# A change to a kernel

A Trainium2 kernel in raw Bass. Each change is traced through the code before it is run; then its result is given, and at the end why.

## The inputs

The reference program's inputs, by name, type and shape:

~~~text
L0_attn_x: float32 [8, 512, 128]
L0_attn_W_qkv: float32 [128, 384]
L0_ffn_gate_weight: float32 [32, 128]
L0_ffn_e_score_correction_bias: float32 [32]
L0_ffn_experts_gate_up: float32 [32, 128, 128]
L0_ffn_experts_down: float32 [32, 128, 64]
L0_ffn_shared_gate_w: float32 [128, 128]
L0_ffn_shared_up_w: float32 [128, 128]
L0_ffn_shared_down_w: float32 [128, 128]
L1_attn_q_w: float32 [128, 128]
L1_attn_q_b: float32 [128]
L1_attn_k_w: float32 [128, 128]
L1_attn_k_b: float32 [128]
L1_attn_v_w: float32 [128, 128]
L1_attn_v_b: float32 [128]
L1_attn_o_w: float32 [128, 128]
L1_attn_o_b: float32 [128]
L1_attn_qn_scale: float32 [128]
L1_attn_kn_scale: float32 [128]
L1_ffn_w_gate: int32 [384, 128]
L1_ffn_w_up: int32 [384, 128]
L1_ffn_w_down: int32 [128, 384]
~~~

## The kernel

This version passes the check below. Parts that the changes do not touch are left out, as marked.

~~~python
import math
from contextlib import ExitStack
import concourse.bass as bass
from concourse import mybir
F32 = mybir.dt.float32
F32R = mybir.dt.float32r
BF16 = mybir.dt.bfloat16
U32 = mybir.dt.uint32
I32 = mybir.dt.int32
ALU = mybir.AluOpType
ACT = mybir.ActivationFunctionType
AX = mybir.AxisListType
P = 128
NB = 8
T = 512
NT = T // P
H = 16
HD = P // H
HG = 4
NG = H // HG
CT = P // HG
PER_O = 2
NO = NG // PER_O
SLOT = CT // PER_O
PARTS = 3
# ... lines 26 to 28 left out
HALF = P // 2
PAIR_DIMS = HD // 2
UN = 2
NU = NG * NT * (HG // UN)
PSLOTS = 4
NE = NG * NT
E = 32
EI = 64
NPAIR = E // 2
FF = NPAIR + 1
TOPG, TOPK, NGRP = 4, 6, 8
ROUTE_SCALE = 2.5
# ... lines 41 to 45 left out
WEIGHT_SCALE = 1.0 / 127.0
S1_N = H * NT
FB = 3
LATE = 8
WARM = (5, 2, 3)
# ... lines 51 to 57 stand in the diff
LOOP_U = 11
LOOP_U1 = 14
V1_AT, RMS_AT, SCALE_AT = 10, 14, 19
FRONT_AT = (16, 21, 24, 28)
FIRST_AT, V_FIRST_AT = (2, 4, 6, 9), 13
FFN_W_AT = range(18, 30)
# ... lines 64 to 70 stand in the diff
def exists(turn, b):
    if not isinstance(b, int):
        return True
# ... lines 74 to 81 stand in the diff
def turn_before(turn, b):
    order = TURNS[:TURNS.index(turn)]
    for back in range(2):
        for t in reversed(order):
            if BANK[t] == BANK[turn] and exists(t, b - back):
                return t, back
# ... lines 88 to 94 left out
def is_first(b):
    return isinstance(b, int) and b == 0
def is_last(b):
    return isinstance(b, int) and b == NB - 1
def layernorm_buffers(ctx, nc, name):
    def sb(n, shape):
        return ctx.enter_context(nc.sbuf_tensor(f"{name}_{n}", shape, F32))
    def sem(n):
        return ctx.enter_context(nc.semaphore(f"{name}_{n}"))
# ... lines 104 to 113 left out
def layernorm_apply(nc, dve, g, ln, b, y):
    X = g["X"]
    dve.wait_ge(ln["pool"], 2 * b + 2)
    for k in range(NT):
        ins = nc.vector.tensor_scalar(X[:, b, k, :], y[:, k, :], ln["mv"][:, k, 0:1], ln["rstd"][:, k:k + 1],
                                      ALU.subtract, ALU.mult)
    ins.then_inc(ln["x_done"], 1)
def layernorm_apply_pool(nc, pool, g, ln, b, y, gate=None):
# ... lines 122 to 127 left out
        nc.gpsimd.tensor_tensor(gate[:, :], g["zero"][:, :], g["zero"][:, :], ALU.add)
    nc.gpsimd.tensor_tensor(g["X"][:, b, :, :], y[:, :, :], ln["rstd"][:, :].unsqueeze(2).broadcast_to(spread),
                            ALU.mult).then_inc(ln["x_done"], 1)
def layernorm_pool(nc, pool, g, ln, b):
    pool.wait_ge(ln["dve"], 2 * NT * (b + 1))
    nc.gpsimd.tensor_tensor(ln["ve"][:, :], ln["mv"][:, :, 1], g["eps"][:, :], ALU.add).then_inc(ln["pool"], 1)
    pool.wait_ge(ln["pool"], 2 * b + 1)
    nc.gpsimd.tensor_tensor(ln["rstd"][:, :], ln["ve"][:, :], g["neg_half"][:, :], ALU.pow).then_inc(ln["pool"], 1)
def v_tiles(flat):
    return flat[:, SLOT:].rearrange("p (k h c) -> p k h c", k=NT, h=H)
# ... lines 138 to 142 left out
def outputs_of(att, n):
    size = PER_O * HG * HD
    return att[:, :, n * size:(n + 1) * size].rearrange("p k (q j c) -> p k j q c", q=PER_O, j=HG)
def divide_outputs(nc, att, n, o, rec, done):
    to, spread = outputs_of(att, n), [P, NT, HG, HD]
    for q in range(PER_O):
        ins = nc.vector.tensor_tensor(to[:, :, :, q, :], o[:, :, :, q, 0:HD],
                                      rec[:, :, :, q].unsqueeze(3).broadcast_to(spread), ALU.mult)
    ins.then_inc(done, 1)
def scale_turned(nc, dve, turned, rec, rows, n, ready, value, rec_done, done):
    parts = turned[:, :].rearrange("p (k q c) -> p k q c", q=PER_O, c=SLOT)
    dve.wait_ge(ready, value)
    nc.vector.tensor_scalar_add(rec[:, :, :], parts[:, :, :, HD], RENORM_EPS).then_inc(rec_done, 1)
# ... lines 156 to 166 left out
def write_first_pairs(sp, scratch, parts, n, done):
    dst = scratch.rearrange("r p t -> p r t")
    for k in range(2):
        src = parts[:, n, 0:2, :] if n == 0 else parts[:, n, 1 + k:2 + k, :].broadcast_to([P, 2, T])
        sp.dma_start(dst[:, 2 * k:2 * k + 2, :], src).then_inc(done, 16)
def write_last_pairs(sp, scratch, parts, n, done):
    dst = scratch.rearrange("r p t -> p r t")
    sp.dma_start(dst[:, 4:6, :], parts[:, n, 0:3:2, :]).then_inc(done, 16)
def write_pairs(sp, scratch, parts, n, done):
    write_first_pairs(sp, scratch, parts, n, done)
    write_last_pairs(sp, scratch, parts, n, done)
def read_pairs(sp, scratch, dst, grp, done, halves=range(2)):
# ... lines 179 to 192 stand in the diff
    eng.wait_ge(split, 3 * k + 3)
    ops.tensor_tensor(parts[:, last, :], rest, parts[:, 1, :], ALU.subtract).then_inc(parts_done, 1)
def walk(eng, units, loop_u=LOOP_U, lead=True):
# ... lines 196 to 198 left out
    with eng.Fori(0, (NB - 2) // 2) as i:
# ... lines 200 to 205 left out
def attention0(outer, nc, g, x_t, w_qkv, select, load_more, more_in, e, m, wide):
    X, ident = g["X"], g["ident"]
    scratch = [[nc.dram_tensor(f"parts_{n}{i}", [PAIRS, P, T], BF16).ap() for i in range(2)] for n in "qk"]
    with ExitStack() as ctx:
        def sb(name, shape, dt=F32):
            return ctx.enter_context(nc.sbuf_tensor("a0_" + name, shape, dt))
        def sem(name):
            return outer.enter_context(nc.semaphore("a0_" + name))
        def at_top(name, shape, at):
            return nc.alloc_sbuf_tensor_at("a0_" + name, shape, F32 if at >= 2 * HH * T * 2 else BF16, offset=wide + at)
        w = sb("w", [P, 3, P])
        xt = [sb(f"xt{i}", [P, T]) for i in range(2)]
        size = HH * T * 2
        qs = [at_top("qs0", [P, HH, T], 0), sb("qs1", [P, HH, T], BF16)]
# ... lines 220 to 232 stand in the diff
        mparts = sb("mparts", [HH * NT * PARTS, P], BF16)
        identb = sb("identb", [P, P], BF16)
        rec, att, ln = e["rec"], e["y"], e["ln0"]
# ... lines 236 to 245 stand in the diff
        first_out = [sem(f"first_out{n}") for n in "qk"]
        first_done, first_high, first_rest, first_mid, first_low = (
            sem("first_" + n) for n in ("done", "high", "rest", "mid", "low"))
        select_in, placed = sem("select_in"), [sem(f"placed{j}") for j in range(PLACED)]
        s1_done, max_done = sem("s1_done"), sem("max_done")
        mt_done, mt_chain, mt_parts, mt_copied = (sem(f"mt_{n}") for n in ("done", "chain", "parts", "copied"))
        s2_done, exp_done, pv_done = sem("s2_done"), sem("exp_done"), sem("pv_done")
        o_taken, ot_done, rec_done, att_done, sum_done = (
            sem(n) for n in ("o_taken", "ot_done", "rec_done", "att_done", "sum_done"))
        S2_C, EXP_C, PV_C, O_C, OT_C, ATT_C = NU, 2, PSLOTS // 2, 1, 2, 1
        PARTS_C, OUT_C, MAX_C, MP_C = 2, 6 * 16, 2 * 16, 2
# ... lines 257 to 262 stand in the diff
            return ps_f[0:HH * NT * PARTS, BANK[f"max{half_no}"], :].bitcast(BF16)[:, 0:P]
# ... lines 264 to 271 stand in the diff
                    write_pairs(sp, scratch[n][p], parts, n, parts_out)
            def first_stacks():
                for n in range(2):
                    sp.wait_ge(first_mid, 2 * n + 2)
                    write_first_pairs(sp, scratch[n][0], parts, n, first_out[n])
                    sp.wait_ge(first_low, 2 * n + 2)
                    write_last_pairs(sp, scratch[n][0], parts, n, first_out[n])
# ... lines 279 to 282 left out
            def ones_rows(i):
                for half in range(2):
                    src = bass.AP(tensor=g["fill"].tensor, offset=0, ap=[[0, PARTS], [1, HH * T]])
                    sp.dma_start(ks[i][HALF * half + QKR:HALF * half + MXR, :, :], src).then_inc(fill_in, 16)
# ... lines 287 to 291 left out
            def max_rows(b, p, half_no):
                sp.wait_ge(mt_copied, 2 * b + half_no + 1)
                for i in range(2):
# ... lines 295 to 303 stand in the diff
                    stack(b + 1, 1 - p, NG - 1, True)
                if qk_on:
                    parts_to_dram(b + 2, p)
                if fore:
                    max_rows(b + 1, 1 - p, 0)
                if qk_on:
# ... lines 310 to 324 stand in the diff
            sp.wait_ge(parts_out, 2 * OUT_C + OUT_C)
            for grp in range(NG - 1):
# ... lines 327 to 335 left out
        @block.scalar
        def _(act):
# ... lines 338 to 349 stand in the diff
            def take_max(b, half_no):
                k = 2 * b + half_no
                act.wait_ge(max_in, MAX_C * k + MAX_C)
                take(mparts[:, :], turned_max(half_no), mt_done, k + 1, mt_copied)
            def units(b, p, u0, u1, qk_on, fore, back, tail):
                for u in range(u0, u1):
                    if back:
                        act.wait_ge(s2_done, NU * b + u + 1 + S2_C)
                        if u % 2 == 0:
                            act.wait_ge(pv_done, NE * b + u // 2 - PSLOTS // 2 + 1 + PV_C)
                        nc.scalar.activation(prob[:, u % PSLOTS, :, :], ps_s[:, u % 2, :, :], ACT.Exp,
                                             scale=float(P) ** -0.5).then_inc(exp_done, 1)
                    for second in range(2):
# ... lines 363 to 384 stand in the diff
                    nc.scalar.activation(parts[:, n, 2 * n, in_half(i)], ps_s[:, n, i, 0:T // 2],
                                         ACT.Copy).then_inc(first_high, 1)
                for i in range(2):
                    act.wait_ge(first_rest, 2 * n + i + 1)
                    nc.scalar.activation(parts[:, n, 1, in_half(i)], rest[:, n, in_half(i)],
                                         ACT.Copy).then_inc(first_mid, 1)
            for k, (n, j) in enumerate(((0, 0), (0, 1), (1, 1))):
                act.wait_ge(first_done, 4 + (1, 3, 4)[k])
# ... lines 393 to 398 stand in the diff
        @block.tensor
        def _(pe):
            pe.sem_inc(s2_done, S2_C)
            pe.sem_inc(pv_done, PV_C)
            pe.sem_inc(ot_done, OT_C)
            def warm_up(count):
                columns = identb[:, :].unsqueeze(1).broadcast_to([P, NT, P])
# ... lines 406 to 408 left out
            warm_up(WARM[0])
            pe.wait_ge(w_in, 16)
# ... lines 411 to 426 stand in the diff
                    pe.wait_ge(placed[h // 2], 2)
                if n % (S1_N // NG) == 0:
                    pe.wait_ge(stack_in[h // HG], 64 * (b + 1))
                nc.tensor.matmul(ps_f[:, bank, :], stack_rows(qs[p], h, QKR)[:, qt * P:(qt + 1) * P],
                                 stack_rows(ks[p], h, QKR), start=True, stop=True).then_inc(s1_done, 1)
            def free_bank(b, t):
                before = turn_before(t, b)
                if before is None:
                    return
# ... lines 436 to 445 stand in the diff
                    pe.wait_ge(att_done, NO * (b - 1) + (int(t[1]) + 1) % NO + ATT_C)
            def take_turn(b, p, t, qk_on, fore, back, tail):
                if isinstance(t, int):
                    if back if t < LATE else fore:
# ... lines 450 to 463 stand in the diff
                        turn_max(b, 0)
                elif t == "max1":
                    if back:
                        free_bank(b, t)
                        turn_max(b - 1, 1)
                elif t == "o1":
                    if tail:
                        free_bank(b, t)
                        turn_o(b - 2, NO - 1)
                elif back:
# ... lines 474 to 477 left out
                    else:
                        free_bank(b, t)
                    turn_o(b - 1, int(t[1]))
            def s2(b, p, u):
# ... lines 482 to 487 stand in the diff
                for i in range(UN):
                    h = grp * HG + pair * UN + i
                    mm = nc.tensor.matmul(ps_s[:, u % 2, i, :], stack_rows(ks[p], h, MXR)[:, kt * P:(kt + 1) * P],
                                          stack_rows(qs[p], h, MXR), start=True, stop=True)
                mm.then_inc(s2_done, 1)
            def pv(b, p, e):
                grp, kt = e // NT, e % NT
                if e == 0:
                    pe.wait_ge(v_taken, b + 1)
# ... lines 497 to 510 left out
            def units(b, p, u0, u1, qk_on, fore, back, tail):
                for u in range(u0, u1):
                    if back:
                        s2(b, p, u)
                    for second in range(2):
                        if second and u % 2 and (back if u > 1 else tail):
                            if u > 1:
                                pv(b, p, u // 2 - 1)
                            else:
# ... lines 520 to 526 stand in the diff
                            pe.wait_ge(max_done, S1_N * NB)
                            pe.wait_ge(mt_copied, 2 * NB)
                            pe.wait_ge(att_done, NO * b + ATT_C)
                        if u == X_AT0[NB - 2]:
                            pe.wait_ge(ln["x_done"], NB)
                        front.tensor(pe, u)
            pe.wait_ge(xt_in[0], 16)
            for n in range(2):
# ... lines 535 to 542 stand in the diff
            pe.wait_ge(first_rest, 4)
            for j in range(PLACED):
                for n in range(2):
# ... lines 546 to 548 left out
                    for k, a in enumerate((2 * n, 1, 2 - 2 * n)):
                        mm = nc.tensor.matmul(ps_s[0:HALF + QKR, n, j, :], sel[:, n, a, j, :], parts[:, n, a, :],
# ... lines 551 to 557 left out
        def _(dve):
            dve.sem_inc(max_in, MAX_C)
            dve.sem_inc(ln["x_done"], 1)
            dve.sem_inc(att_done, ATT_C)
            dve.wait_ge(g["consts_in"], 16)
            nc.vector.tensor_copy(identb[:, :], ident[:, :]).then_inc(cleared, 1)
            for i in range(2):
                nc.vector.memset(v_tiles(va[i])[:, :, :, HD + 1:CT], 0.0)
                nc.vector.memset(va[i][:, 0:SLOT], 0.0).then_inc(cleared, 1)
                nc.vector.memset(v_tiles(va[i])[:, :, :, HD:HD + 1], 1.0).then_inc(cleared, 1)
# ... lines 568 to 575 left out
            def divide(b, n):
# ... lines 577 to 581 left out
                nc.vector.reciprocal(rec[:, :, :, :], o[:, :, :, :, HD]).then_inc(rec_done, 1)
# ... lines 583 to 587 left out
            def units(b, p, u0, u1, qk_on, fore, back, tail):
                for u in range(u0, u1):
                    for second in range(2):
                        for t in turns_of(u, second):
# ... lines 592 to 597 left out
                            if isinstance(t, int) and (back if t < LATE else fore):
                                reduce_max(*score_of(t, b), BANK[t])
                    if is_last(b):
                        front.vector(dve, u)
            for n in range(2):
                for i in range(2):
                    dve.wait_ge(first_high, 2 * n + i + 1)
                    nc.vector.tensor_tensor(rest[:, n, in_half(i)], ps_s[:, n, i, 0:T // 2],
                                            parts[:, n, 2 * n, in_half(i)], ALU.subtract).then_inc(first_rest, 1)
                for i in range(2):
# ... lines 608 to 615 stand in the diff
        @block.gpsimd
        def _(pool):
            pool.sem_inc(parts_done, 2 + PARTS_C)
            pool.sem_inc(parts_out, 2 * OUT_C)
            pool.sem_inc(split, 6)
            pool.sem_inc(mt_parts, MP_C)
            def split_max(b, half_no):
                k = 2 * b + half_no
                src = nmax[:, half_no, :, :]
                zero = g["zero"][:, :].unsqueeze(2).broadcast_to(list(mrest.shape))
                pool.wait_ge(mt_done, k)
                pool.wait_ge(max_done, S1_N * b + S1_N // 2 * (half_no + 1))
                nc.gpsimd.tensor_tensor(msplit[:, :, 0, :], src, zero, ALU.add).then_inc(mt_chain, 1)
                pool.wait_ge(mt_chain, 3 * k + 1)
                nc.gpsimd.tensor_tensor(mrest[:, :, :], src, msplit[:, :, 0, :], ALU.subtract).then_inc(mt_chain, 1)
                pool.wait_ge(mt_chain, 3 * k + 2)
                nc.gpsimd.tensor_tensor(msplit[:, :, 1, :], mrest[:, :, :], zero, ALU.add).then_inc(mt_chain, 1)
# ... lines 633 to 635 left out
            def add_x(b):
                pool.wait_ge(att_done, NO * (b + 1) + ATT_C)
                nc.gpsimd.tensor_tensor(att[:, :, :], att[:, :, :], X[:, b, :, :], ALU.add).then_inc(sum_done, 1)
            def split_qk(b, n):
                if isinstance(b, int) and b == 1:
# ... lines 641 to 649 stand in the diff
                if u0 == 0 and is_first(b):
                    front.split_weight(pool, 0)
                if u0 == 0 and tail:
                    add_x(b - 1)
                    layernorm_pool(nc, pool, g, ln, b - 1)
                    layernorm_apply_pool(nc, pool, g, ln, b - 1, att, pool_gate)
                if u1 == NU and qk_on:
                    split_qk(b + 2, 0)
                    split_qk(b + 2, 1)
# ... lines 659 to 669 stand in the diff
                        front.split_weight(pool, 5)
                if u1 == NU and is_last(b):
                    front.gpsimd(pool)
# ... lines 673 to 679 left out
class Front:
    def __init__(self, nc, g, m, ps_x, ps_l, xt):
        self.nc, self.g, self.m, self.ps_x, self.ps_l, self.xt = nc, g, m, ps_x, ps_l, xt
# ... lines 683 to 706 left out
    def scalar(self, act, u):
        if u == EXP_AT:
            act.wait_ge(self.m["l_taken"], 2)
            logits = self.g["exp_logits"][:, 0:2 * NT, :]
            self.nc.scalar.activation(logits, logits, ACT.Exp, scale=-1.0).then_inc(self.m["exp_done"], 1)
    def scalar_end(self, act):
        act.wait_ge(self.m["l_taken"], NB - 1)
        logits = self.g["exp_logits"][:, 2 * NT:(NB - 1) * NT, :]
        self.nc.scalar.activation(logits, logits, ACT.Exp, scale=-1.0).then_inc(self.m["exp_done"], 1)
# ... lines 716 to 747 left out
            nc.vector.tensor_copy(m["ct"][:, :], self.ps_x[0:E, :]).then_inc(m["ct_taken"], 1)
# ... lines 749 to 753 left out
    def gpsimd(self, pool):
        nc, m = self.nc, self.m
        for i, b in enumerate(X_POOL):
            xt = self.xt[b % 2][:, :]
# ... lines 758 to 762 left out
    def split_weight(self, pool, k):
        nc, m, n = self.nc, self.m, k // 2
        raw, hi, lo = (m[name][n][:, :, :] for name in ("raw", "hi", "lo"))
        if k % 2 == 0:
            zero = self.g["zero"][:, :].unsqueeze(2).broadcast_to([P, FF, P])
# ... lines 768 to 778 left out
class FirstOutput:
# ... lines 780 to 818 left out
    def vector(self, dve, ps, j):
        nc, e, m, rec, att = self.nc, self.e, self.m, self.rec, self.att
        last = NO * NB - 1
# ... lines 822 to 846 left out
def attention1_early(ctx, nc, first, wide):
    def sem(name):
        return ctx.enter_context(nc.semaphore("a1_" + name))
# ... lines 850 to 875 left out
PARTS_C, OUT_C, R_C, FN = 2, 6 * 16, 1, 4
# ... lines 877 to 880 left out
def rotary_product(nc, turned, ps, bias, cos, sin, third):
    if third == 0:
        return nc.vector.scalar_tensor_tensor(turned[:, 0, :], ps, bias, cos[:, :], ALU.add, ALU.mult)
    to, src = ((0, HALF), (HALF, 0))[third - 1]
    return nc.vector.scalar_tensor_tensor(turned[to:to + HALF, 1, :], ps[src:src + HALF, :], bias[src:src + HALF, :],
                                          sin[src:src + HALF, :], ALU.add, ALU.mult)
def rotary_products(nc, turned, ps, bias, cos, sin, taken):
    for third in range(3):
        ins = rotary_product(nc, turned, ps, bias, cos, sin, third)
    ins.then_inc(taken, 1)
class Head:
# ... lines 892 to 917 left out
    def scalar(self, act, k):
# ... lines 919 to 925 left out
        for n in range(2):
            hi = 2 * n
# ... lines 928 to 933 left out
    def vector_first(self, dve, k):
# ... lines 935 to 939 left out
        for n in range(2):
            hi, lo = 2 * n, 2 - 2 * n
            if k - 1 - HEAD_QK[n] in range(3):
# ... lines 943 to 946 left out
                ins = rotary_product(nc, turned, self.ps_t, c["bqk"][:, n:n + 1], c["cos"], c["sin"], third)
# ... lines 948 to 951 left out
                nc.vector.tensor_tensor(e["qk"][:, n, :], turned[:, 0, :], turned[:, 1, :],
                                        ALU.add).then_inc(e["rope_done"], 1)
# ... lines 954 to 957 left out
                nc.vector.tensor_tensor(e["rest"][:, :], e["qk"][:, n, :], e["parts"][:, n, hi, :],
                                        ALU.subtract).then_inc(e["head"][n], 1)
            if k == HEAD_PARTS[n] + 2:
                dve.wait_ge(e["head"][n], 3)
                nc.vector.tensor_tensor(e["parts"][:, n, lo, :], e["rest"][:, :], e["parts"][:, n, 1, :],
                                        ALU.subtract).then_inc(e["parts_done"], 1)
# ... lines 964 to 1019 left out
def read_weights(sp, m, row, j):
    for i in range(2):
        src = m["r"]["weights"][bass.ds(row + i, 1), :].broadcast_to([EI, T])
# ... lines 1023 to 1032 left out
def attention1(ctx, nc, g, c, e, xh, xl, ff):
    X, ident = g["X"], g["ident"]
    with ExitStack() as inner:
        def sb(name, shape, dt=F32):
            return ctx.enter_context(nc.sbuf_tensor("a1_" + name, shape, dt))
        def sem(name):
            return ctx.enter_context(nc.semaphore("a1_" + name))
        w, bqk, norm_scale, vb, ob, cos, sin = (c[n] for n in ATT1_SHAPES)
        xb, xr, ms, rr, xrh, xrl, wh, wl, turned, qk, rest, parts = (
# ... lines 1042 to 1045 left out
        xt = [e["xt0"], sb("xt1", [P, T])]
        qs = [e["qs0"], sb("qs1", [P, HH, T], BF16)]
        ks = [e["ks0"], sb("ks1", [P, HH, T], BF16)]
        va = [sb(f"va{i}", [P, SLOT + NT * H * CT]) for i in range(2)]
        prob = sb("prob", [P, PSLOTS, UN, T])
# ... lines 1051 to 1053 left out
        ps_s = inner.enter_context(nc.psum_tensor("a1_ps_s", [P, 2, UN, T], F32))
        ps_f = inner.enter_context(nc.psum_tensor("a1_ps_f", [P, 2, T], F32))
        ps_o = inner.enter_context(nc.psum_tensor("a1_ps_o", [P, T], F32))
        ps_t = inner.enter_context(nc.psum_tensor("a1_ps_t", [P, NT, P], F32))
        x_step, x_pow, xr_done, xrh_done, f_done, f_taken, rope_done, split, parts_done, parts_out, stack_in = (
            e[n] for n in ("x_step", "x_pow", "xr_done", "xrh_done", "f_done", "f_taken", "rope_done", "split",
                           "parts_done", "parts_out", "stack_in"))
        cleared, v_done, v_taken = sem("cleared"), sem("v_done"), sem("v_taken")
# ... lines 1062 to 1104 left out
            def v_product(b, p):
                pe.wait_ge(f_taken, FN * (b + 1))
                for kt in range(NT):
                    mm = nc.tensor.matmul(ps_f[:, 1, kt * P:(kt + 1) * P], xt[p][:, kt * P:(kt + 1) * P],
                                          w[:, 2, :], start=True, stop=True)
                mm.then_inc(v_done, 1)
# ... lines 1111 to 1230 left out
            def take_v(b, p):
                if not isinstance(b, int) or b >= 2:
                    dve.wait_ge(pv_done, NE * (b - 1) + PV_C)
                if isinstance(b, int) and b < 2:
                    dve.wait_ge(cleared, 2 * b + 2)
                dve.wait_ge(v_done, b + 1)
                nc.vector.tensor_tensor(v_tiles(va[p])[:, :, :, 0:HD],
                                        ps_f[:, 1, :].rearrange("p (k h d) -> p k h d", k=NT, h=H),
                                        vb[:, :].rearrange("p (h d) -> p h d", h=H).unsqueeze(1).broadcast_to(
                                            [P, NT, H, HD]), ALU.add).then_inc(v_taken, 1)
# ... lines 1241 to 1343 left out
        last = NO * NB - 1
# ... lines 1345 to 1385 left out
    def sb(name, shape):
        return ctx.enter_context(nc.sbuf_tensor("g_" + name, shape, F32))
    def sem(name):
        return ctx.enter_context(nc.semaphore(name))
    return {"X": sb("X", [P, NB, NT, P]), "ident": sb("ident", [P, P]), "eps": sb("eps", [P, NT]),
            "neg_half": sb("neg_half", [P, NT]), "zero": sb("zero", [P, 1]), "x": x, "fill": fill, "ident_in": ident_in,
            "x_in": sem("x_in"), "x_out": sem("x_out"), "consts_in": sem("consts_in"), "consts": sem("consts")}
# ... lines 1393 to 1404 left out
    def sb(name, shape, dt=F32):
        return ctx.enter_context(nc.sbuf_tensor("r_" + name, shape, dt))
# ... lines 1407 to 1435 left out
        ins = v.tensor_scalar(e1[:, :, :], g["exp_logits"][:, bass.ds(b * NT, NT), :], 1.0, None, ALU.add)
    elif k == 1:
        ins = v.reciprocal(score[:, :, :], e1[:, :, :])
    elif k == 2:
        ins = v.tensor_tensor(sfc[:, :, :], score[:, :, :], g["bias"][:, :].unsqueeze(1).broadcast_to([P, NT, E]),
                              ALU.add)
    elif k == 3:
        ins = v.tensor_reduce(r["gmax"][:, :, :], sfc[:, :, :].rearrange(groups, g=NGRP), AX.X, ALU.max)
    elif k == 4:
        ins = largest(r["gmax"])
    elif k == 5:
        ins = v.tensor_copy(r["gneed"][:, :, 0:TOPG], r["top"][:, :, 0:TOPG])
    elif k == 6:
        ins = take_out(r["gleft"], r["gneed"], r["gmax"])
    elif k == 7:
        sfc_g = sfc[:, :, :].rearrange(groups, g=NGRP)
        ins = v.scalar_tensor_tensor(sfc_g, r["gleft"][:, :, :].unsqueeze(3).broadcast_to([P, NT, NGRP, E // NGRP]),
                                     TAKEN, sfc_g, ALU.is_equal, ALU.mult)
    elif k == 8:
        ins = largest(sfc)
    elif k == 9:
        ins = v.tensor_copy(r["need"][:, :, 0:TOPK], r["top"][:, :, 0:TOPK])
    elif k == 10:
        ins = take_out(r["left"], r["need"], sfc)
    elif k == 11:
        ins = v.scalar_tensor_tensor(score[:, :, :], r["left"][:, :, :], TAKEN, score[:, :, :], ALU.is_equal, ALU.mult)
    elif k == 12:
        ins = v.tensor_reduce(den[:, :], score[:, :, :], AX.X, ALU.add)
    elif k == 13:
        ins = v.tensor_scalar_add(den[:, :], den[:, :], 1e-20)
    elif k == 14:
        ins = v.reciprocal(den[:, :], den[:, :])
    elif k == 15:
        ins = v.scalar_tensor_tensor(score[:, :, :], score[:, :, :], ROUTE_SCALE,
                                     den[:, :].unsqueeze(2).broadcast_to([P, NT, E]), ALU.mult, ALU.mult)
    ins.then_inc(vec, 1)
def feed_forward(nc, g, name, n_un, xh, xl, wg, wu, wd, m, first, after):
    with ExitStack() as ctx:
        def sb(n, shape, dt=F32):
            return ctx.enter_context(nc.sbuf_tensor(f"{name}_{n}", shape, dt))
        def sem(n):
            return ctx.enter_context(nc.semaphore(f"{name}_{n}"))
# ... lines 1478 to 1516 left out
        bank = lambda j: j % RG
# ... lines 1518 to 1579 left out
        def _(pe):
            pe.sem_inc(d_done, C)
            def product(dst, w, x_parts, j):
                hi, lo = x_parts
# ... lines 1584 to 1609 left out
            def turn(b):
# ... lines 1611 to 1779 left out
                pool.sem_inc(head.e["parts_done"], PARTS_C)
                pool.sem_inc(head.e["parts_out"], OUT_C)
                pool.sem_inc(head.e["split"], 6)
            walk(pool, step)
def last_stage(nc, g, last, prepared, xh, xl, wg, wu, wd, out):
    with ExitStack() as ctx:
        def sb(n, shape, dt=F32):
            return ctx.enter_context(nc.sbuf_tensor("ff_" + n, shape, dt))
        def sem(n):
            return ctx.enter_context(nc.semaphore("ff_" + n))
        X = g["X"]
# ... lines 1791 to 1798 left out
        ps = ctx.enter_context(nc.psum_tensor("ff_ps", [P, 8, T], F32))
# ... lines 1800 to 1821 left out
        def _(pe):
# ... lines 1823 to 1851 left out
            def turn(b):
# ... lines 1853 to 1895 left out
        def _(dve):
# ... lines 1897 to 1910 left out
            def apply_last():
                b = NB - 1
                dve.wait_ge(ln_last["pool"], 2)
                for k in range(NT):
                    ins = nc.vector.tensor_scalar(X[:, b, k, :], tiles(b)[:, k, :], ln_last["mv"][:, k, 0:1],
# ... lines 1916 to 1951 left out
def prepare_ffn_weights(nc, dve, ff, w, n):
    done = ff["done"]
    _, ints, hi, lo = ff["weights"][n // 4]
    if n:
        dve.wait_ge(done, n)
    if n % 4 == 0:
        ins = nc.vector.tensor_copy(w, ints[:, :, :])
    elif n % 4 == 1:
        ins = nc.vector.tensor_scalar(w, w, WEIGHT_SCALE, None, ALU.mult)
    elif n % 4 == 2:
        ins = nc.vector.tensor_copy(hi[:, :, :], w)
    else:
        ins = nc.vector.tensor_tensor(lo[:, :, :], w, hi[:, :, :], ALU.subtract)
    ins.then_inc(done, 1)
def program(nc, ident, fill, x, x_t, w_qkv, select, gate_t, bias, wg, wu, wd, w1, b1, v_b, o_b, qn, kn, cos, sin,
            fg, fu, fd, out):
    with ExitStack() as ctx:
        g = shared(ctx, nc, x, ident, fill)
        c1 = {n: ctx.enter_context(nc.sbuf_tensor("a1_" + n, shape, F32)) for n, shape in ATT1_SHAPES.items()}
        c1_in = ctx.enter_context(nc.semaphore("a1_in"))
        wide = nc.sbuf_usable_end // 32 * 32 - 2 * NB * T * 4 - SLOT * 4
        raw_at = nc.sbuf_base
        raw = [ctx.enter_context(nc.sbuf_tensor(f"moe_w{n}", [P, FF, P], F32)) for n in "gud"]
# ... lines 1975 to 1977 left out
        with ExitStack() as part:
            def sb(name, shape, dt=F32, ctx=part):
                return ctx.enter_context(nc.sbuf_tensor(name, shape, dt))
# ... lines 1981 to 1988 stand in the diff
                                for i, n in enumerate("hl"))
            for name in ("w_split", "x_turned", "x_copied", "x_hi", "x_free", "x_split", "l_done", "l_taken", "exp_done",
                         "ct_turned", "ct_taken", "c_out"):
                m[name] = sem(name)
            m["cw"] = nc.alloc_sbuf_tensor_at("moe_cw", [P, RC, T], F32, offset=wide - RC * T * 4)
            m["cw_in"] = [sem(f"cw_in{i}") for i in range(RC)]
            moe_in = sem("in")
            def load_moe(sp):
                for dst, src, done in zip(raw, (wg, wu, wd), m["w_in"]):
                    sp.dma_start(dst[:, :, :], src).then_inc(done, 16)
                sp.dma_start(m["gate"][:, :], gate_t).then_inc(moe_in, 16)
                sp.dma_start(g["bias"][:, :], bass.AP(tensor=bias.tensor, offset=0,
                                                      ap=[[0, P], [1, E]])).then_inc(moe_in, 16)
            def load_attention1(sp):
                for dst, src in ((c1["w"][:, :, :], w1), (c1["bqk"][:, :], b1), (c1["cos"][:, :], cos),
# ... lines 2004 to 2007 left out
                    sp.dma_start(dst, src).then_inc(c1_in, 16)
# ... lines 2009 to 2017 left out
            first = attention0(part, nc, g, x_t, w_qkv, select, load_more, all_in, early, m, wide)
            feed_forward(nc, g, "moe", FF, m["xh"], m["xl"], *zip(m["hi"], m["lo"]), m, first, (early, c1))
        with ExitStack() as part:
            def sb(name, shape, dt=F32):
                return part.enter_context(nc.sbuf_tensor(name, shape, dt))
            shape = [P, NH3, P]
            ff = {"in": part.enter_context(nc.semaphore("ff_in")), "done": part.enter_context(nc.semaphore("ff_done")),
# ... lines 2025 to 2027 left out
            last = attention1(part, nc, g, c1, early, xh, xl, ff)
# ... lines 2029 to 2094 left out
~~~

## The check

Each version is built for the chip and then run in the instruction-level simulator with its race detector on. The run must end, and the outputs must be finite and agree with the reference within bounds. A version can fail by a data race, a semaphore race, a deadlock, NaN or inf, wrong values, a read of memory that it has not written, or a refusal by the build. The simulator fills memory that was never written with NaN and refuses most reads of bytes that still belong to an earlier tile.

## Change 1, to the kernel above

~~~diff
--- before.py
+++ after.py
@@ -51,7 +51,10 @@
 PLACED = 2
 RC, CW_EARLY = 8, 3
 HH = H // 2
-V_AT, Q_AT, K_AT = 16, 25, 33
+V_AT = 16
+EARLY = [("q", 1), ("k", 1), ("v", 0), ("v", 1)] + [(name, b) for b in range(2, NB) for name in "qkv"]
+EARLY_U = 5
+EARLY_BANKS = 4
 MT_AT = (47, 11)
 OT_AT = (46, 9)
 STATS_AT = 16
@@ -64,7 +67,7 @@
 OUT_AT, SCALED_AT, PROJECT_AT, NORM1_AT, X_AT = 2, (2, 20), (2, 6), 9, 13
 ATT1_SHAPES = {"w": [P, 3 + NO, P], "bqk": [P, 2], "norm_scale": [P, 2], "vb": [P, P], "ob": [P, P], "cos": [P, T],
                "sin": [P, T]}
-GUEST_AT = {"v": V_AT, "q": Q_AT, "k": K_AT, "max0": MT_AT[0], "max1": MT_AT[1],
+GUEST_AT = {"max0": MT_AT[0], "max1": MT_AT[1],
             "o0": OT_AT[0], "o1": OT_AT[1]}
 TURNS = [t for n in range(S1_N) for t in [g for g, at in GUEST_AT.items() if at == n] + [n]]
 BANK = {t: i % FB for i, t in enumerate(TURNS)}
@@ -74,8 +77,7 @@
     if isinstance(turn, int):
         first, last = (1, NB) if turn < LATE else (0, NB - 1)
     else:
-        first, last = {"q": (0, NB - 2), "k": (0, NB - 2), "v": (0, NB - 1), "max0": (0, NB - 1),
-                       "o1": (2, NB)}.get(turn, (1, NB))
+        first, last = {"max0": (0, NB - 1), "o1": (2, NB)}.get(turn, (1, NB))
     return first <= b <= last
 def score_of(turn, b):
     return (b, turn + S1_N - LATE) if turn < LATE else (b + 1, turn - LATE)
@@ -179,14 +181,18 @@
     for i in halves:
         src = bass.AP(tensor=scratch.tensor, offset=(i * HH + 2 * grp) * T, ap=[[H * T, QKR], [1, 2 * T]])
         sp.dma_start(dst[HALF * i:HALF * i + QKR, 2 * grp:2 * grp + 2, :], src).then_inc(done, 16)
-def split_in_parts(eng, ops, src, rest, parts, k, split, parts_done, zero=None):
+def split_in_parts(eng, ops, src, rest, parts, k, split, parts_done, zero=None, gate=None):
     first, last = (0, 2) if k % 2 == 0 else (2, 0)
     def copy(dst, a):
         if zero is None:
             return ops.tensor_copy(dst, a)
         return ops.tensor_tensor(dst, a, zero, ALU.add)
+    if gate is not None:
+        ops.tensor_tensor(gate[:, 0:1], zero[:, 0:1], zero[:, 0:1], ALU.add)
     copy(parts[:, first, :], src).then_inc(split, 1)
     eng.wait_ge(split, 3 * k + 1)
+    if gate is not None:
+        ops.tensor_tensor(gate[:, 1:2], zero[:, 0:1], zero[:, 0:1], ALU.add)
     ops.tensor_tensor(rest, src, parts[:, first, :], ALU.subtract).then_inc(split, 1)
     eng.wait_ge(split, 3 * k + 2)
     copy(parts[:, 1, :], rest).then_inc(split, 1)
@@ -220,13 +226,13 @@
         ks = [at_top("ks0", [P, HH, T], size), sb("ks1", [P, HH, T], BF16)]
         v_size = SLOT + NT * H * CT
         va = [at_top("va0", [P, v_size], 2 * size), sb("va1", [P, v_size])]
-        qk, rest = (at_top(name, [P, 2, T], 2 * size + v_size * 4 + i * 2 * T * 4) for i, name in enumerate(("qk", "rest")))
+        rest = at_top("rest", [P, 2, T], 2 * size + v_size * 4 + 2 * T * 4)
         parts = e["parts0"]
         prob = sb("prob", [P, PSLOTS, UN, T])
         osb = [sb("osb0", [P, T]), e["dsb"]]
         sel = prob[:, PSLOTS - 1, :, :].rearrange("p i t -> p (i t)").bitcast(BF16)[:, 0:2 * PARTS * PLACED * (HALF + QKR)]
         sel = sel.rearrange("p (n a j m) -> p n a j m", n=2, a=PARTS, j=PLACED)
-        pool_gate = sb("pool_gate", [P, 1])
+        pool_gate, qk_gate = sb("pool_gate", [P, 1]), sb("qk_gate", [P, 4])
         nmax = sb("nmax", [P, 2, 2, HH * NT // 2])
         mrest = sb("mrest", [P, 2, HH * NT // 2])
         msplit = sb("msplit", [P, 2, PARTS, HH * NT // 2], BF16)
@@ -236,10 +242,9 @@
         ps_s = ctx.enter_context(nc.psum_tensor("a0_ps_s", [P, 2, UN, T], F32))
         ps_f = ctx.enter_context(nc.psum_tensor("a0_ps_f", [P, FB, T], F32))
         ps_o = ctx.enter_context(nc.psum_tensor("a0_ps_o", [P, T], F32))
-        w_in, x_in, xt_in = sem("w_in"), g["x_in"], [sem(f"xt_in{i}") for i in range(2)]
+        w_in, x_in, xt_in = sem("w_in"), g["x_in"], [sem(f"xt_in{i}") for i in range(NB // 2 + 1)]
         cleared = sem("cleared")
-        q_done, k_done, v_done = sem("q_done"), sem("k_done"), sem("v_done")
-        q_taken, k_taken, v_taken = sem("q_taken"), sem("k_taken"), sem("v_taken")
+        early_done, early_taken, v_taken = sem("early_done"), sem("early_taken"), sem("v_taken")
         split, parts_done = sem("split"), sem("parts_done")
         parts_out, fill_in, max_in = sem("parts_out"), sem("fill_in"), sem("max_in")
         stack_in = [sem(f"stack_in{i}") for i in range(NG)]
@@ -257,6 +262,10 @@
         def out_bank(b, n):
             return 0 if is_last(b) else BANK[f"o{n}"]
         front = Front(nc, g, m, ps_f[:, 1, :], ps_f[:, 2, :], xt)
+        def early_x(b):
+            return xt[b][:, :] if b < 2 else prob[:, (b - 2) // UN, (b - 2) % UN, :]
+        def early_bank(j):
+            return ps_s[:, j % EARLY_BANKS // UN, j % UN, :]
         def in_half(i):
             return slice(i * T // 2, (i + 1) * T // 2)
         def turned_max(half_no):
@@ -264,8 +273,11 @@
         block = g["block"]
         @block.sync
         def _(sp):
-            def load_xt(b, p):
-                sp.dma_start(xt[p][:, :], x_t[:, bass.ds(b * T, T)]).then_inc(xt_in[p], 16)
+            def load_xt(b):
+                sp.dma_start(xt[b][:, :], x_t[:, b * T:(b + 1) * T]).then_inc(xt_in[b], 16)
+            def load_two(b):
+                sp.dma_start(prob[:, b // 2 - 1, :, :].rearrange("p i t -> p (i t)"),
+                             x_t[:, b * T:(b + 2) * T]).then_inc(xt_in[b // 2 + 1], 16)
             def parts_to_dram(b, p):
                 for n in range(2):
                     sp.wait_ge(parts_done, 2 * b + n + 1 + PARTS_C)
@@ -295,9 +307,6 @@
                     sp.dma_start(qs[p][HALF * i + QKR:HALF * i + MXR, half_no * HH // 2:(half_no + 1) * HH // 2, :],
                                  mparts[i * PARTS * HH * NT // 2:(i + 1) * PARTS * HH * NT // 2, :]).then_inc(max_in, 16)
             def step(b, p, qk_on, fore, back):
-                if qk_on:
-                    sp.wait_ge(v_done, b + 1)
-                    load_xt(b + 2, p)
                 if back:
                     max_rows(b, p, 1)
                 if fore and back:
@@ -310,15 +319,18 @@
                     sp.wait_ge(parts_out, OUT_C * (b + 3) + OUT_C)
                     for grp in range(NG - 1):
                         stack(b + 2, p, grp, True)
-            load_xt(0, 0)
+            load_xt(0)
             sp.dma_start(w[:, :, :], w_qkv.rearrange("d (a c) -> d a c", a=3)).then_inc(w_in, 16)
             sp.dma_start(sel, select.rearrange("d (n a j m) -> d n a j m", n=2, a=PARTS, j=PLACED)).then_inc(select_in, 16)
-            load_xt(1, 1)
+            load_xt(1)
             ones_rows(1)
+            load_two(2)
             first_stacks()
             for j in range(PLACED):
                 sp.wait_ge(placed[j], 2)
             ones_rows(0)
+            load_two(4)
+            load_two(6)
             sp.dma_start(X[:, :, :, :], g["x"].rearrange("b (k p) d -> p b k d", p=P)).then_inc(x_in, 16)
             parts_to_dram(1, 1)
             max_rows(0, 0, 0)
@@ -338,12 +350,21 @@
             def take(dst, src, ready, value, done):
                 act.wait_ge(ready, value)
                 nc.scalar.activation(dst, src, ACT.Copy).then_inc(done, 1)
-            def take_v(b, p):
-                take(v_tiles(va[p])[:, :, :, 0:HD],
-                     ps_f[:, BANK["v"], :].rearrange("p (k h d) -> p k h d", k=NT, h=H), v_done, b + 1, v_taken)
-            def take_qk(b, n):
-                act.wait_ge(parts_done, 2 * b + n - 1 + PARTS_C)
-                take(qk[:, n, :], ps_f[:, BANK["qk"[n]], :], (q_done, k_done)[n], b + 1, (q_taken, k_taken)[n])
+            def head_tiles(tile):
+                return tile.rearrange("p (k h d) -> p k h d", k=NT, h=H)
+            def place_v(b, p):
+                nc.scalar.activation(v_tiles(va[p])[:, :, :, 0:HD], head_tiles(m["early_v"][:, b - 2, :]),
+                                     ACT.Copy).then_inc(v_taken, 1)
+            def take_early(j):
+                name, b = EARLY[j]
+                act.wait_ge(early_done, j + 1)
+                if name == "v" and b < 2:
+                    ins = nc.scalar.activation(v_tiles(va[b])[:, :, :, 0:HD], head_tiles(early_bank(j)), ACT.Copy)
+                elif name == "v":
+                    ins = nc.scalar.activation(m["early_v"][:, b - 2, :], early_bank(j), ACT.Copy)
+                else:
+                    ins = nc.scalar.activation(m["early_qk"][:, b - 1, "qk".index(name), :], early_bank(j), ACT.Copy)
+                ins.then_inc(early_taken, 1)
             def take_o(b, n):
                 act.wait_ge(ot_done, NO * b + n - 1 + OT_C)
                 take(osb[n][:, :], ps_o[:, :], pv_done, NE * b + PER_O * NT * (n + 1) + PV_C, o_taken)
@@ -363,22 +384,20 @@
                         if second and u % 16 == 1 and (back if u > 16 else tail):
                             take_o(*((b, u // 16 - 1) if u > 16 else (b - 1, NO - 1)))
                         for t in turns_of(u, second):
-                            if fore and t == "v":
-                                take_v(b + 1, 1 - p)
-                            if qk_on and t == "q":
-                                take_qk(b + 2, 0)
-                            if qk_on and t == "k":
-                                take_qk(b + 2, 1)
+                            if fore and back and t == V_AT and not is_first(b):
+                                place_v(b + 1, 1 - p)
                             if fore and t == "max0":
                                 take_max(b + 1, 0)
                             if back and t == "max1":
                                 take_max(b, 1)
+                    if not back and u - EARLY_U in range(len(EARLY)):
+                        take_early(u - EARLY_U)
                     if is_last(b):
                         front.scalar(act, u)
             act.sem_inc(exp_done, EXP_C)
             act.sem_inc(o_taken, O_C)
             act.wait_ge(g["consts"], 3)
-            nc.scalar.activation(prob[:, 0, 0, 0:1], g["zero"][:, :], ACT.Exp)
+            nc.scalar.activation(prob[:, PSLOTS - 1, UN - 1, T - 1:T], g["zero"][:, :], ACT.Exp)
             for n in range(2):
                 for i in range(2):
                     act.wait_ge(first_done, 2 * n + i + 1)
@@ -393,6 +412,7 @@
                 nc.scalar.activation((qs, ks)[n][0][0:HALF + QKR, j, :], ps_s[0:HALF + QKR, n, j, :],
                                      ACT.Copy).then_inc(placed[j], 1)
             act.wait_ge(cleared, 5)
+            act.sem_inc(v_taken, 2)
             walk(act, units)
             front.scalar_end(act)
             take_o(NB - 1, NO - 1)
@@ -411,16 +431,21 @@
             def turn_max(b, half_no):
                 pe.wait_ge(mt_parts, 2 * b + half_no + 1 + MP_C)
                 nc.tensor.transpose(turned_max(half_no), msplit[:, :, :, :], identb[:, :]).then_inc(mt_done, 1)
-            def v_product(b, p):
-                pe.wait_ge(xt_in[p], 8 * (b - p) + 16)
-                for kt in range(NT):
-                    mm = nc.tensor.matmul(ps_f[:, BANK["v"], kt * P:(kt + 1) * P], xt[p][:, kt * P:(kt + 1) * P],
-                                          w[:, 2, :], start=True, stop=True)
-                mm.then_inc(v_done, 1)
-            def qk_product(b, p, n):
-                pe.wait_ge(xt_in[p], 8 * (b - p) + 16)
-                nc.tensor.matmul(ps_f[:, BANK["qk"[n]], :], w[:, n, :], xt[p][:, :], start=True,
-                                 stop=True).then_inc((q_done, k_done)[n], 1)
+            def early_product(j):
+                name, b = EARLY[j]
+                if b == 1 or b % 2 == 0:
+                    pe.wait_ge(xt_in[b if b < 2 else b // 2 + 1], 16)
+                if j < EARLY_BANKS:
+                    pe.wait_ge(placed[j % UN], 2)
+                else:
+                    pe.wait_ge(early_taken, j - EARLY_BANKS + 1)
+                if name == "v":
+                    for kt in range(NT):
+                        mm = nc.tensor.matmul(early_bank(j)[:, kt * P:(kt + 1) * P], early_x(b)[:, kt * P:(kt + 1) * P],
+                                              w[:, 2, :], start=True, stop=True)
+                else:
+                    mm = nc.tensor.matmul(early_bank(j), w[:, "qk".index(name), :], early_x(b), start=True, stop=True)
+                mm.then_inc(early_done, 1)
             def s1(b, p, n, bank):
                 h, qt = s1_place(n)
                 if is_first(b) and n in range(0, PLACED * 2 * NT, 2 * NT):
@@ -436,10 +461,6 @@
                 t, b = before[0], b - before[1]
                 if isinstance(t, int):
                     pe.wait_ge(max_done, S1_N * b + t - LATE + 1)
-                elif t in "qk":
-                    pe.wait_ge(q_taken if t == "q" else k_taken, b + 2)
-                elif t == "v":
-                    pe.wait_ge(v_taken, b + 1)
                 elif t in ("max0", "max1"):
                     pe.wait_ge(mt_copied, 2 * b + (t == "max0"))
                 else:
@@ -450,14 +471,6 @@
                         free_bank(b, t)
                         score_b, n = score_of(t, b - 1)
                         s1(score_b, 1 - p if t < LATE else p, n, BANK[t])
-                elif t == "v":
-                    if fore:
-                        free_bank(b, t)
-                        v_product(b, p)
-                elif t in "qk":
-                    if qk_on:
-                        free_bank(b, t)
-                        qk_product(b + 1, 1 - p, "qk".index(t))
                 elif t == "max0":
                     if fore:
                         free_bank(b, t)
@@ -482,6 +495,7 @@
                 grp, kt, pair = u // (2 * NT), u // 2 % NT, u % 2
                 if is_first(b) and u == 0:
                     pe.wait_ge(fill_in, 4 * 16)
+                    pe.wait_ge(early_taken, len(EARLY))
                 if u in (0, NU // 2):
                     pe.wait_ge(max_in, MAX_C * (2 * b + u // (NU // 2) + 1) + MAX_C)
                 pe.wait_ge(exp_done, NU * b + u - 1 + EXP_C)
@@ -520,7 +534,9 @@
                                 pv(b - 1, 1 - p, NE - 1)
                         for t in turns_of(u, second):
                             take_turn(b + 1, 1 - p, t, qk_on, fore, back, tail)
-                    if not back and 2 * u >= LATE:
+                    if not back and u - EARLY_U in range(len(EARLY)):
+                        early_product(u - EARLY_U)
+                    elif not back and 2 * u >= LATE:
                         warm_up(WARM[2])
                     if is_last(b):
                         if u == X_AT0[0]:
@@ -535,8 +551,6 @@
                 for i in range(2):
                     nc.tensor.matmul(ps_s[:, n, i, 0:T // 2], w[:, n, :], xt[0][:, in_half(i)], start=True,
                                      stop=True).then_inc(first_done, 1)
-            pe.sem_inc(q_done, 1)
-            pe.sem_inc(k_done, 1)
             pe.sem_inc(stack_in[0], 64)
             warm_up(WARM[1])
             pe.wait_ge(select_in, 16)
@@ -608,8 +622,6 @@
                     dve.wait_ge(first_mid, 2 * n + i + 1)
                     nc.vector.tensor_tensor(parts[:, n, 2 - 2 * n, in_half(i)], rest[:, n, in_half(i)],
                                             parts[:, n, 1, in_half(i)], ALU.subtract).then_inc(first_low, 1)
-            dve.sem_inc(q_taken, 1)
-            dve.sem_inc(k_taken, 1)
             dve.wait_ge(first_done, 4 + 2)
             nc.vector.tensor_copy(ks[0][0:HALF + QKR, 0, :], ps_s[0:HALF + QKR, 1, 0, :]).then_inc(placed[0], 1)
             walk(dve, units)
@@ -641,9 +653,10 @@
                     pool.wait_ge(first_out[0], OUT_C // 2)
                     pool.wait_ge(first_out[1], OUT_C // 2)
                 pool.wait_ge(parts_out, OUT_C * b + OUT_C)
-                pool.wait_ge((q_taken, k_taken)[n], b + 1)
-                split_in_parts(pool, nc.gpsimd, qk[:, n, :], rest[:, n, :], parts[:, n, :, :], 2 * b + n, split,
-                               parts_done, g["zero"][:, :].broadcast_to([P, T]))
+                if isinstance(b, int) and b == 1:
+                    pool.wait_ge(early_taken, n + 1)
+                split_in_parts(pool, nc.gpsimd, m["early_qk"][:, b - 1, n, :], rest[:, n, :], parts[:, n, :, :], 2 * b + n, split,
+                               parts_done, g["zero"][:, :].broadcast_to([P, T]), qk_gate[:, 2 * n:2 * n + 2])
             def units(b, p, u0, u1, qk_on, fore, back, tail):
                 if u0 == 0 and back:
                     split_max(b, 1)
@@ -659,11 +672,13 @@
                 if u1 == NU and fore:
                     if isinstance(b, int) and b == NB - 2:
                         pool.wait_ge(ln["x_done"], NB - 1)
+                        pool.wait_ge(v_taken, NB)
                         front.split_weight(pool, 1)
                         front.split_weight(pool, 2)
                     split_max(b + 1, 0)
                     if isinstance(b, int) and b < 0:
                         pool.wait_ge(x_in, 16)
+                        pool.wait_ge(early_taken, len(EARLY))
                     if isinstance(b, int) and b == NB - 2:
                         front.split_weight(pool, 3)
                         front.split_weight(pool, 4)
@@ -1981,8 +1996,13 @@
             def sem(name):
                 return part.enter_context(nc.semaphore("moe_" + name))
             g["bias"], g["exp_logits"] = sb("moe_bias", [P, E]), sb("moe_exp", [P, NB * NT, E])
-            m = {"raw": raw, "gate": sb("router_gate", [P, E]), "mark": sb("moe_mark", [P, 1]), "ct": sb("moe_ct", [E, T]),
-                 "hi": [sb(f"moe_whi{n}", [P, FF, P], F32R) for n in "gud"],
+            gate, mark, ct = sb("router_gate", [P, E]), sb("moe_mark", [P, 1]), sb("moe_ct", [E, T])
+            first_hi = sb("moe_whig", [P, FF, P], F32R)
+            early_at = nc.sbuf_base
+            m = {"raw": raw, "gate": gate, "mark": mark, "ct": ct,
+                 "early_qk": nc.alloc_sbuf_tensor_at("a0_early_qk", [P, NB - 1, 2, T], F32, offset=early_at),
+                 "early_v": nc.alloc_sbuf_tensor_at("a0_early_v", [P, NB - 2, T], F32, offset=early_at + (NB - 1) * 2 * T * 4),
+                 "hi": [first_hi] + [sb(f"moe_whi{n}", [P, FF, P], F32R) for n in "ud"],
                  "lo": [sb(f"moe_wlo{n}", [P, FF, P], F32R) for n in "gud"],
                  "r": router_buffers(part, nc, g), "w_in": [sem(f"w_in{n}") for n in "gud"]}
             m["xh"], m["xl"] = (nc.alloc_sbuf_tensor_at(f"moe_x{n}", [P, NB, T], F32R, offset=wide + i * NB * T * 4)
~~~

### Trace

1. Hunks in order.
- Constants: `Q_AT`, `K_AT` go; `EARLY` has 4 + 6·3 = 22 entries, `EARLY_U`=5, `EARLY_BANKS`=4.
- `GUEST_AT`, `exists`, `free_bank`, `take_turn`: v, q, k leave the ps_f rotation.
- `split_in_parts`: two dummy Pool writes to `qk_gate`.
- Buffers: `qk` goes, `rest` keeps its address, `qk_gate` is new, `xt_in` has 5 semaphores, `early_done`/`early_taken` replace five.
- SP: per-step `load_xt` and its `v_done` wait go; `load_two` fills prob slots 0 to 2.
- ACT: `take_early`, `place_v`, dummy Exp moved, `sem_inc(v_taken, 2)`.
- PE: `early_product`; s2 waits for 22 takes. DVE: two sem_incs go.
- Pool: reads `early_qk`; waits on `early_taken` and `v_taken`.
- `program`: `early_qk`, `early_v` overlay the hi/lo weights after `first_hi`.

2. Loads. `load_two(2)`, (4), (6) write prob slots 0, 1, 2 and raise xt_in[2], [3], [4]. `early_x(b)` for b=2 is slot 0,0; for 5 slot 1,1; for 7 slot 2,1. Waits: b=1 on xt_in[1]; 0, 2, 4, 6 on xt_in[0], [2], [3], [4]; odd blocks follow their pair. Each semaphore takes one DMA and is awaited at 16, so no partial count is mixed.

3. Does the moved Exp hit `sel`? `sel` lies in slot 3 from byte 0 and takes 12·(64+QKR)·2 bytes; with QKR at most 64 that is 3072. The dummy writes byte 4092. Slot 0, its old place, now receives a DMA, so the move was needed.

4. PSUM. j=0..3 use ps_s (0,0), (0,1), (1,0), (1,1). Earlier readers are the placement copies of (n,j), counted by `placed[j]` to 2, with the DVE copy of (1,0) in placed[0]. `pe.wait_ge(placed[j % UN], 2)` covers each bank. For j=4 the wait is early_taken 1, the take of j=0; for j=21 it is 18, the take of j=17, and 21%4=17%4=1. Then s2 at b=0, u=0 waits for 22. No PE write meets an ACT read in one bank.

5. Who runs the 22 units? The lead trip has `back` false, u=5..26, inside 0..31. PE and ACT use the same range. Could they block? At u=23 PE does max0, which needs Pool's `split_max(0,0)`. Pool first does `split_qk(1, n)`, needing early_taken 1 and 2, supplied at u=5, 6. Its wait for 22 stands after `split_max`, so it does not hold up the mt_parts that PE needs. ACT's `take_max` at u=23 needs only that transpose. SP's `parts_to_dram(1,1)` needs the same two takes, which now come earlier than turn 25 did. No cycle appears.

6. Prob reuse: PE reads prob in the early products; ACT's first Exp waits for s2_done, and s2 stands behind early_taken 22, each after its early_done. Slot 0 is free before Exp writes it.

7. v_taken starts at 2 before va[0], va[1] are filled. Does pv(0) pass too soon? It does pass its own wait, but PE has already waited for early_taken 22 in s2(0,0), including j=2, 3. The values are in. Block b≥2 needs b+1, and `place_v(b)` makes 2+(b-1)=b+1. All increments are ACT's.

8. `place_v` carries no wait of its own. It writes va[1-p] for b+1, the buffer pv(b-1) reads. The old v_done ordered this through PE. Trace ACT at b=1: at u=1, second, `take_o(0, 1)` waits pv_done at 0+2·4·2+PV_C=16+PV_C, all pv of block 0; turn 16 comes at u=8 if two turns fall in a unit (`turns_of` is unseen; `2 * u >= LATE` agrees). For b=6 the same wait is 96+PV_C, all of block 5. That `take_o` closes the overwrite.

9. Can `place_v(1)` happen with index -1 in the dynamic loop? `is_first` sees only integers. `LOOP_U`=11 and u=8 mean b=0 reaches turn 16 before the rotated loop, if the unseen walk splits there; three double trips then place 2..7 with early_v indices 0..5, within NB-2=6. The body of `walk` is left out, so this rests on the constant. ACT reading its own early_v writes is ordered through early_taken, PE and s2_done.

10. early_qk index b-1: split_qk(1) reads 0 and split_qk(7) reads 6, of 7. For b≥2 Pool has waited for 22. The read is elementwise fp32 in SBUF, legal on Pool; `zero[:, 0:1]` is [P,1] and each written column of `gate` is [P,1]. The gate columns are read by nobody.

11. Removed q_taken also ordered scratch reuse: parts of b+2 overwrite block b's DRAM. Now Pool at trip b first runs `split_max(b, 1)`, waiting max_done 64(b+1). Those scores follow the stack_in waits of all groups, so the reads landed before split_qk(b+2), parts_done and the SP write. For `rest` and parts at block 1, first_out[n] at 48 requires first_low on SP, so ACT's and DVE's use is finished. parts_out guards later parts.

12. SP's dropped v_done wait stood before max_rows and stack. max_rows waits mt_copied and parts_to_dram waits parts_done; the body of `stack`, called with True, is left out.

13. Overlay. A weight tile is 17·128·4=8704 bytes. early_qk is 7·4096=28672, early_v 6·2048=12288, together 40960; five tiles after `first_hi` make 43520, so the router buffers stay clear. Block 0 writes only first_hi. split_weight 1 onwards runs at b=6 after `pool.wait_ge(v_taken, NB)`: 8 is place_v(7), done in ACT trip 6. early_qk's last Pool reads were in trip 5, same core and partitions, with waits between. PE and DMA never read this area early.

14. Banks: indices drop by 3 past turn 33, so mod 3 o1, max1, o0, max0 remain 0, 0, 0, 2. `turn_before` finds the predecessor, and the wrap 68 mod 3 equals 71 mod 3. The last-trip front still waits for max_done, mt_copied and att_done. Semaphores: five out, two plus three in.

15. Weighing: no fault was met. The riskiest new access is the unguarded `place_v` write to va, closed by `take_o(*((b, u // 16 - 1) if u > 16 else (b - 1, NO - 1)))` with its pv_done wait; next is the overlay, closed by `pool.wait_ge(v_taken, NB)`. Residual doubt lies in the unseen walk and stack. The forecast is a pass.

Verdict before the run: it passes the check (chance of passing: 83 in 100).

### Result

The version passed the check. It also gave the right result on a Trainium2 chip.

## Why change 1 passed

A near version failed with a data race:

~~~text
PsumBankConflict: PSUM bank conflict (core 0): PE WRITE(a0_ps_s) and the earlier Activation READ(a0_ps_s) both use PSUM bank 1, partitions 0-31, and nothing orders them: the earlier instruction is Activation instruction #11 and engine PE is only synchronized with Activation instructions through #10.
Prior Instruction I-357 : ACT Activation wait:S[a0_first_done]>=7 out=[dt.bfloat16@a0_qs0_76_set+512:[[4096, 112], [1, 512]]] in=[dt.float32@a0_ps_s_set+512:[[2048, 112], [1, 512]], 0, 1, 0] func=ActivationFunctionType.Copy  update:S[a0_placed1]++1
[cut]
~~~

From that version to this one (the hunks that bear on the fault; 4 others are left out):

~~~diff
--- before.py
+++ after.py
@@ -432,5 +436,7 @@
                 if b == 1 or b % 2 == 0:
                     pe.wait_ge(xt_in[b if b < 2 else b // 2 + 1], 16)
-                if j >= EARLY_BANKS:
+                if j < EARLY_BANKS:
+                    pe.wait_ge(placed[j % UN], 2)
+                else:
                     pe.wait_ge(early_taken, j - EARLY_BANKS + 1)
                 if name == "v":
~~~

The riskiest spot is the handover of `ps_s` from the placement copies to the early products. `early_bank(j)` for j = 0 to 3 returns the four `ps_s` banks, which those copies read as (n, j). The line `pe.wait_ge(placed[j % UN], 2)` covers all four: `placed[0]` counts the copies (0,0) and (1,0), `placed[1]` counts (0,1) and (1,1).

The near version waited only for `j >= EARLY_BANKS`. Its message names the ACT copy that waits `first_done>=7`, reads `ps_s` at +512 and raises `a0_placed1`: this is (0,1), bank 1. PE was synchronized with Activation only through #10. The PE write is likely the product j = 1, issued at u = 6. PE's other wait on `placed[1]` stands in `s1` at n = 8, which is turn 16, near u = 8, so it comes too late.

The rule is that two engines' accesses to one PSUM bank and quadrant need an order. Both the message and the PSUM page of the Trainium skill state it. From j = 4 on, `early_taken` at j - 3 frees the bank, and 22 takes precede the first `s2`. The later reuse of `va` is closed by the `pv_done` wait in `take_o`.

Four hunks of the near diff are not printed, so what else they change cannot be read here. The message concerns only `ps_s`, and no printed run isolates the `qk_gate` writes of change 1.

The trace in hindsight. The forecast was right. Step 4 decided it: it matched each early bank with its placement copy and with `placed[j % UN]`, the very line the near version lacks. Step 15 ranks `place_v` and the overlay as the riskiest accesses, while the near run broke at the bank handover that step 4 had already closed. Steps 8 and 9 rested on the unprinted `turns_of` and `walk`, step 12 on the unprinted `stack`, and step 11 also on the unprinted `s1_place`. The simulator pass settles these for the checker, and the correct chip run is separate evidence for the chip.

To carry over. When new matmuls borrow PSUM banks from a start-up phase, match each first write with the last reader of that bank, on every engine, and find a wait placed before the write; a wait on the same semaphore further down the PE queue does not help.
